# A change to a kernel

A Trainium2 kernel in raw Bass for eight cores. Each change is traced through the code before it is run; then its result is given, and at the end why.

## The inputs

From the reference program:

~~~python
kernel_name = 'mk_rec_standalone_d1_rec_r8_43b0fc'
~~~

The reference program's inputs, by name, type and shape, before any split over the cores:

~~~text
r_dense: float32 [2048, 13]
r_sparse_idx: int32 [2048, 26]
L0_rec_bias: float32 [1, 1]
L0_rec_emb_tables: float32 [26, 12500, 64]
L0_rec_lin_tables: float32 [26, 12500]
L0_rec_Wd: float32 [13, 64]
L0_rec_Wld: float32 [13, 1]
L0_rec_bld: float32 [1]
L0_rec_W1: float32 [1728, 1024]
L0_rec_W2: float32 [1024, 512]
L0_rec_W3: float32 [512, 256]
L0_rec_Wout: float32 [256, 1]
~~~

## The kernel

This version passes the check below.

~~~python
from contextlib import ExitStack
import concourse.bass as bass
from concourse import mybir
F32 = mybir.dt.float32
F32R = mybir.dt.float32r
I32 = mybir.dt.int32
BF16 = mybir.dt.bfloat16
ALU = mybir.AluOpType
ACT = mybir.ActivationFunctionType
AX = mybir.AxisListType
P = 128
CORES = 8
BATCH, FEATURES, VOCAB, DIM, ND = 2048 // CORES, 26, 12500, 64, 13
H1, H2, H3 = 1024, 512, 256
TILES = BATCH // P
ROW = DIM + 1
AUG = ND + 2
FPC = P // DIM
CHUNKS = FEATURES // FPC
PAIR = FPC * ROW
EMB = slice(1, 1 + P)
STEPS = TILES * CHUNKS
BANK = 512
HALVES = H1 // BANK
K2, K3 = H1 // P, H2 // P
PIECE = 2 * P
Q1, Q2 = H1 // PIECE, H2 // PIECE
XRING = 4
STAGES = 4
EARLY = 2
AHEAD = 4
S_SPACED, FILL = 2, 600
DEEP, PLACES = 2, 4
BLOCKS = [(0, 4), (4, 8), (8, 12), (12, 13)]
NB = len(BLOCKS)
PARTS = NB + 1
UNITS = CHUNKS + 1
DENSE_UNIT = 6
UNIT_OF = [c if c < DENSE_UNIT else c + 1 for c in range(CHUNKS)]
W1_PARTS = [(0, 1), (1, 2), (2, 4), (4, 6), (6, 8), (8, 10), (10, 12), (12, 14), (14, 16), (16, 18)]
PART_OF = [next(j for j, (u0, u1) in enumerate(W1_PARTS) if u0 <= u < u1) for u in range(UNITS + 4)]
DENSE_WITH = {8: 0, CHUNKS + 3: 1}
KPU = H1 // H2
ALL_UNITS = UNITS + K2 // KPU
W3_BEHIND = 18
SQUARES_WITH = {CHUNKS + 1: (0, 1), CHUNKS + 2: (2, 3)}
S_HIDDEN1 = CHUNKS
S_LAYER2 = CHUNKS + 1
S_FM = CHUNKS + 2
S_RELU2 = S_LAYER2 + K2
S_LAYER3 = S_RELU2 + 1
FM_SUM, FM_Y = 2, 4
def deepfm(nc, table, idx, dense_t, dense_w, w1, w2, w3, out):
    with ExitStack() as ctx:
        def sb(name, shape, dt):
            return ctx.enter_context(nc.sbuf_tensor(name, shape, dt))
        def sem(name):
            return ctx.enter_context(nc.semaphore(name))
        w1_hi, w1_lo = sb("w1_hi", [P, UNITS, H1], F32R), sb("w1_lo", [P, UNITS, H1], F32R)
        stage = sb("stage", [P, STAGES, H1], F32)
        w2_hi, w2_lo = sb("w2_hi", [P, K2, H2], F32R), sb("w2_lo", [P, K2, H2], F32R)
        w3_all = sb("w3_all", [P, (K3 + 1) * H3], F32)
        w3_sb = w3_all[:, 0:K3 * H3].rearrange("p (k n) -> p k n", n=H3)
        wo = w3_all[:, K3 * H3:]
        raw_idx = sb("raw_idx", [P, TILES, FEATURES], I32)
        feature = sb("feature", [P, TILES, FEATURES], I32)
        table_of = sb("table_of", [P, TILES, FEATURES], F32)
        held_idx = sb("held_idx", [P, TILES, FEATURES], F32)
        rows = sb("rows", [P, TILES, FEATURES], I32)
        emb = sb("emb", [P, TILES, CHUNKS, PAIR], F32)
        ident = sb("ident", [P, P], F32)
        fill = sb("fill", [P, FILL], F32)
        dense = sb("dense", [AUG, BATCH], F32)
        dw = sb("dw", [AUG, P + 1], F32)
        xd = sb("xd", [P, BATCH], F32R)
        x_hi, x_lo = sb("x_hi", [P, XRING, P], F32R), sb("x_lo", [P, XRING, P], F32R)
        hidden1 = sb("hidden1", [P, H1], F32)
        hidden2, products = hidden1[:, 0:H2], hidden1[:, H2:H2 + H3]
        h1_hi, h1_lo = sb("h1_hi", [P, K2, P], F32R), sb("h1_lo", [P, K2, P], F32R)
        h2_t = sb("h2_t", [P, K3, P], F32)
        junk = sb("junk", [P, BANK], BF16)
        part = sb("part", [P, PARTS + 1, PAIR], F32)
        sum_pair = sb("sum_pair", [P, PAIR], F32)
        sum_e = sb("sum_e", [P, DIM], F32)
        linear = sb("linear", [P, TILES], F32)
        sq_parts = sb("sq_parts", [P, TILES, PARTS], F32)
        sq = sb("sq", [P, TILES], F32)
        sum_sq = sb("sum_sq", [P, TILES], F32)
        shallow = sb("shallow", [P, TILES], F32)
        deep = sb("deep", [P, TILES], F32)
        y = sb("y", [P, TILES], F32)
        acc1 = ctx.enter_context(nc.psum_tensor("acc1", [P, TILES, HALVES, BANK], F32))
        late = ctx.enter_context(nc.psum_tensor("late", [P, 2, BANK], F32))
        acc2, acc3 = late[:, 0, :], late[:, 1, :]
        tp = ctx.enter_context(nc.psum_tensor("tp", [P, 2, BANK], F32))
        tpd = tp[:, 1, :]
        s_idx, s_dense = sem("idx_landed"), sem("dense_landed")
        s_w3 = sem("w3_landed")
        s_w1 = [sem(f"w1_landed{j}") for j in range(len(W1_PARTS))]
        s_feature, s_ident, s_zero = sem("feature_numbered"), sem("ident_ready"), sem("part_zeroed")
        s_fill = sem("scratch_filled")
        s_calc, s_rows = sem("rows_chain"), sem("rows_ready")
        s_chunk = [sem(f"chunk_landed{s}") for s in range(STEPS)]
        s_demb, s_xdhi, s_xdlo, s_dpart = (sem("dense_embedded"), sem("xd_hi_ready"), sem("xd_lo_ready"),
                                           sem("dense_sums_copied"))
        s_t, s_xhi, s_xlo, s_xused = sem("transposed"), sem("x_hi_ready"), sem("x_lo_ready"), sem("x_used")
        s_whp, s_whi, s_wlo = sem("w1_hi_in_psum"), sem("w_hi_ready"), sem("w_lo_ready")
        s_sq, s_sums, s_fm = sem("squares_done"), sem("block_sums"), sem("fm_chain")
        s_l1, s_r1a, s_r1v = sem("l1_done"), sem("relu1_act"), sem("relu1_dve")
        s_t1, s_h1hi, s_h1lo = sem("h1_transposed"), sem("h1_hi_ready"), sem("h1_lo_ready")
        s_l2, s_r2a, s_r2v = sem("l2_done"), sem("relu2_act"), sem("relu2_dve")
        s_t2, s_h2a, s_h2v = sem("h2_transposed"), sem("h2_copied_act"), sem("h2_copied_dve")
        s_shallow = sem("shallow_chain")
        s_l3, s_deep, s_y, s_out = sem("l3_done"), sem("deep_ready"), sem("y_ready"), sem("out_landed")
        def xt(s):
            at = s // 2 % (PLACES // 2) * P
            return tp[:, s % 2, at:at + P]
        def piece1_t(t, q):
            if t == 0:
                return acc1[:, 0, q // 2, (q % 2) * PIECE:(q % 2 + 1) * PIECE]
            return tp[:, q, 0:PIECE] if q < 2 else acc1[:, 0, q - 2, 0:PIECE]
        def piece2_t(t, r):
            return acc1[:, 0, r, 0:PIECE] if t == 0 else tp[:, r, 0:PIECE]
        def acc2_half(t, r):
            if t == 0:
                return acc2[:, r * PIECE:(r + 1) * PIECE]
            return (acc2 if r == 0 else acc3)[:, 0:PIECE]
        def acc3_of(t):
            return acc3[:, 0:H3] if t == 0 else acc1[:, 1, 0, 0:H3]
        def unit_parts(u):
            if u < UNITS:
                return w1_hi[:, u, :], w1_lo[:, u, :]
            k = (u - UNITS) * KPU
            return tuple(w[:, k:k + KPU, :].rearrange("p k n -> p (k n)") for w in (w2_hi, w2_lo))
        def rounded(u):
            banks = acc1[:, 1, :, :] if u % 2 == 0 else late[:, :, :]
            return banks.rearrange("p h n -> p (h n)")
        def square_count(t, b):
            return TILES + (NB + 1) * t + b + 1
        def step_done(s):
            t, c = divmod(s, CHUNKS)
            if c == CHUNKS - 1:
                return s_l1, HALVES * (t + 1)
            return s_xused, s - t + 1
        block = ctx.enter_context(nc.Block())
        @block.sync
        def _(sp):
            sp.dma_start(raw_idx[:, :, :], idx.rearrange("(p t) f -> p t f", t=TILES)).then_inc(s_idx, 16)
            for j, (u0, u1) in enumerate(W1_PARTS):
                if u1 > STAGES:
                    sp.wait_ge(s_whi, u1 - STAGES)
                    sp.wait_ge(s_wlo, u1 - STAGES)
                at = u0 % STAGES
                w, first = (w1, 0) if u0 < UNITS else (w2, UNITS)
                sp.dma_start(stage[:, at:at + u1 - u0, :], w[:, (u0 - first) * H1:(u1 - first) * H1].rearrange(
                    "p (u n) -> p u n", n=H1)).then_inc(s_w1[j], 16)
            sp.wait_ge(s_t, W3_BEHIND)
            sp.dma_start(w3_all[:, :], w3).then_inc(s_w3, 16)
            sp.wait_ge(s_y, TILES)
            sp.dma_start(out.rearrange("(p t) o -> p (t o)", t=TILES), y[:, :]).then_inc(s_out, 16)
            sp.wait_ge(s_out, 16)
        @block.gpsimd
        def _(pool):
            pool.iota(feature[:, :, :], pattern=[[0, TILES], [1, FEATURES]], base=0,
                      channel_multiplier=0).then_inc(s_feature, 1)
            pool.memset(ident[:, :], 0.0).then_inc(s_ident, 1)
            pool.wait_ge(s_ident, 1)
            pool.affine_select(out=ident[:, :], in_=ident[:, :], compare_op=ALU.not_equal, fill=1.0, base=0,
                               pattern=[[-1, P]], channel_multiplier=1).then_inc(s_ident, 1)
            pool.wait_ge(s_rows, 1)
            for s in range(STEPS):
                t, c = divmod(s, CHUNKS)
                if s >= AHEAD:
                    pool.wait_ge(s_t, s - AHEAD + 1)
                if s >= S_SPACED:
                    if s > S_SPACED:
                        pool.wait_ge(s_fill, s - S_SPACED)
                    pool.memset(fill[:, :], 0.0).then_inc(s_fill, 1)
                for f in range(FPC):
                    row = rows[:, t, FPC * c + f:FPC * c + f + 1]
                    pool.indirect_dma_start(
                        out=emb[:, t, c, f * ROW:(f + 1) * ROW], out_offset=None, in_=table[:, :],
                        in_offset=bass.IndirectOffsetOnAxis(ap=row, axis=0)).then_inc(s_chunk[s], 16)
        @block.scalar
        def _(act):
            act.dma_start(dw[:, :], dense_w).then_inc(s_dense, 16)
            act.dma_start(dense[:, :], dense_t).then_inc(s_dense, 16)
            def square(before, x, total):
                if before > 0:
                    act.wait_ge(s_sq, before)
                shape = junk[:, 0:x.free_size()]
                if len(x.shape) == 3:
                    shape = shape.rearrange("p (c d) -> p c d", d=x.shape[2])
                nc.scalar.activation(shape, x, ACT.Square, accum_out=total).then_inc(s_sq, 1)
            def dense_squares():
                act.wait_ge(s_dpart, 1)
                for t in range(TILES):
                    square(t, part[:, t * PARTS, ROW:ROW + DIM], sq_parts[:, t, NB:NB + 1])
            def x_step(s):
                act.wait_ge(s_t, s + 1)
                if s >= XRING:
                    act.wait_ge(*step_done(s - XRING))
                nc.scalar.activation(x_hi[:, s % XRING, :], xt(s), ACT.Copy).then_inc(s_xhi, 1)
            def split_weights(u):
                act.wait_ge(s_w1[PART_OF[u]], 16)
                if u >= 2:
                    act.wait_ge(s_wlo, u - 1)
                if u < UNITS:
                    nc.scalar.activation(rounded(u).bitcast(F32R), stage[:, u % STAGES, :],
                                         ACT.Copy).then_inc(s_whp, 1)
                nc.scalar.activation(unit_parts(u)[0], stage[:, u % STAGES, :], ACT.Copy).then_inc(s_whi, 1)
            def block_squares(t, b):
                c0, c1 = BLOCKS[b]
                for cc in range(c0, c1):
                    act.wait_ge(s_chunk[t * CHUNKS + cc], 16 * FPC)
                square(square_count(t, b) - 1, emb[:, t, c0:c1, EMB], sq_parts[:, t, b:b + 1])
            def relu1(t):
                act.wait_ge(s_l1, HALVES * t + 1)
                for q in range(Q1 // 2):
                    nc.scalar.activation(hidden1[:, q * PIECE:(q + 1) * PIECE],
                                         acc1[:, t, 0, q * PIECE:(q + 1) * PIECE], ACT.Relu).then_inc(s_r1a, 1)
            def split1(t):
                for q in range(Q1):
                    act.wait_ge(s_t1, Q1 * t + (q // 2 * 2 + 2 if t == 0 else q + 1))
                    nc.scalar.activation(h1_hi[:, 2 * q:2 * q + 2, :],
                                         piece1_t(t, q).rearrange("p (k n) -> p k n", n=P),
                                         ACT.Copy).then_inc(s_h1hi, 1)
            def relu2(t):
                act.wait_ge(s_l2, 1 if t == 0 else 2)
                nc.scalar.activation(hidden2[:, 0:PIECE], acc2_half(t, 0), ACT.Relu).then_inc(s_r2a, 1)
            def copy2(t):
                act.wait_ge(s_t2, Q2 * t + 1)
                nc.scalar.activation(h2_t[:, 0:2, :], piece2_t(t, 0).rearrange("p (k n) -> p k n", n=P),
                                     ACT.Copy).then_inc(s_h2a, 1)
            def sum_squares(t):
                act.wait_ge(s_fm, FM_SUM * t + 2)
                square(square_count(t, NB) - 1, sum_e[:, :], sum_sq[:, t:t + 1])
            act.wait_ge(s_demb, 1)
            nc.scalar.activation(xd[:, :], tpd[:, 0:BATCH], ACT.Copy).then_inc(s_xdhi, 1)
            split_weights(0)
            dense_squares()
            for u in range(1, EARLY):
                split_weights(u)
            for s in range(STEPS):
                x_step(s)
                if s == S_HIDDEN1 + 1:
                    relu1(0)
                    split1(0)
                if s == S_RELU2 + 1:
                    relu2(0)
                if s == S_RELU2 + 2:
                    copy2(0)
                if s + EARLY < ALL_UNITS:
                    split_weights(s + EARLY)
                for b in SQUARES_WITH.get(s, ()):
                    block_squares(0, b)
                for b, (c0, c1) in enumerate(BLOCKS):
                    if s == CHUNKS + c1 - 1:
                        block_squares(1, b)
                if s == S_FM:
                    sum_squares(0)
            relu1(1)
            split1(1)
            sum_squares(1)
            relu2(1)
            copy2(1)
        @block.vector
        def _(dve):
            def number_rows():
                nc.vector.scalar_tensor_tensor(table_of[:, :, :], raw_idx[:, :, :], 0.0, feature[:, :, :],
                                               ALU.is_lt, ALU.add).then_inc(s_calc, 1)
                nc.vector.tensor_scalar(held_idx[:, :, :], raw_idx[:, :, :], float(VOCAB - 1), float(-VOCAB), ALU.min,
                                        ALU.max).then_inc(s_calc, 1)
                dve.wait_ge(s_calc, 2)
                nc.vector.scalar_tensor_tensor(rows[:, :, :], table_of[:, :, :], float(VOCAB), held_idx[:, :, :],
                                               ALU.mult, ALU.add).then_inc(s_rows, 1)
            def rest(lo, whole, hi):
                return nc.vector.tensor_tensor(lo, whole, hi, ALU.subtract)
            def split_weights(u):
                hi, lo = unit_parts(u)
                if u < UNITS:
                    dve.wait_ge(s_whp, u + 1)
                else:
                    dve.wait_ge(s_whi, u + 1)
                rest(lo, stage[:, u % STAGES, :], rounded(u) if u < UNITS else hi.bitcast(F32)).then_inc(s_wlo, 1)
            def x_step(s):
                dve.wait_ge(s_xhi, s + 1)
                rest(x_lo[:, s % XRING, :], xt(s),
                     x_hi[:, s % XRING, :].bitcast(F32)).then_inc(s_xlo, 1)
            def block_sums(s):
                t, c = divmod(s, CHUNKS)
                for b, (c0, c1) in enumerate(BLOCKS):
                    if c == c1 - 1:
                        for cc in range(c0, c1):
                            dve.wait_ge(s_chunk[t * CHUNKS + cc], 16 * FPC)
                        if t > 0:
                            dve.wait_ge(s_fm, FM_SUM * t)
                        nc.vector.tensor_reduce(part[:, 1 + b, :], emb[:, t, c0:c1, :].rearrange("p c d -> p d c"),
                                                AX.X, ALU.add).then_inc(s_sums, 1)
            def relu1(t):
                dve.wait_ge(s_l1, HALVES * t + 2)
                for q in range(Q1 // 2, Q1):
                    at = (q - Q1 // 2) * PIECE
                    nc.vector.tensor_scalar_max(hidden1[:, q * PIECE:(q + 1) * PIECE],
                                                acc1[:, t, 1, at:at + PIECE], 0.0).then_inc(s_r1v, 1)
            def split1(t):
                for q in range(Q1):
                    dve.wait_ge(s_h1hi, Q1 * t + (q // 2 * 2 + 2 if t == 0 else q + 1))
                    rest(h1_lo[:, 2 * q:2 * q + 2, :], piece1_t(t, q).rearrange("p (k n) -> p k n", n=P),
                         h1_hi[:, 2 * q:2 * q + 2, :].bitcast(F32)).then_inc(s_h1lo, 1)
            def relu2(t):
                if t == 0:
                    dve.wait_ge(s_r2a, 1)
                else:
                    dve.wait_ge(s_l2, 3)
                nc.vector.tensor_scalar_max(hidden2[:, PIECE:2 * PIECE], acc2_half(t, 1), 0.0).then_inc(s_r2v, 1)
            def copy2(t):
                dve.wait_ge(s_t2, Q2 * t + 2)
                nc.vector.tensor_copy(h2_t[:, 2:4, :],
                                      piece2_t(t, 1).rearrange("p (k n) -> p k n", n=P)).then_inc(s_h2v, 1)
            def fm_sums(t):
                dve.wait_ge(s_sums, NB * (t + 1))
                dve.wait_ge(s_zero, 1)
                if t > 0:
                    dve.wait_ge(s_shallow, FM_Y * t)
                nc.vector.tensor_reduce(sum_pair[:, :], part[:, t:t + PARTS, :].rearrange("p n d -> p d n"),
                                        AX.X, ALU.add).then_inc(s_fm, 1)
                dve.wait_ge(s_fm, FM_SUM * t + 1)
                if t > 0:
                    dve.wait_ge(s_sq, square_count(0, NB))
                nc.vector.tensor_tensor(sum_e[:, :], sum_pair[:, 1:1 + DIM], sum_pair[:, ROW:ROW + DIM],
                                        ALU.add).then_inc(s_fm, 1)
            def fm_out(t):
                at = slice(t, t + 1)
                dve.wait_ge(s_sq, square_count(t, NB))
                nc.vector.tensor_reduce(sq[:, at], sq_parts[:, t, :], AX.X, ALU.add).then_inc(s_shallow, 1)
                nc.vector.tensor_tensor(linear[:, at], sum_pair[:, 0:1], sum_pair[:, PAIR - 1:PAIR],
                                        ALU.add).then_inc(s_shallow, 1)
                dve.wait_ge(s_shallow, FM_Y * t + 2)
                nc.vector.tensor_tensor(sq[:, at], sum_sq[:, at], sq[:, at], ALU.subtract).then_inc(s_shallow, 1)
                dve.wait_ge(s_shallow, FM_Y * t + 3)
                nc.vector.scalar_tensor_tensor(shallow[:, at], sq[:, at], 0.5, linear[:, at], ALU.mult,
                                               ALU.add).then_inc(s_shallow, 1)
            def layer4(t):
                dve.wait_ge(s_l3, t + 1)
                if t == 0:
                    dve.wait_ge(s_w3, 16)
                else:
                    dve.wait_ge(s_deep, t)
                nc.vector.scalar_tensor_tensor(products[:, :], acc3_of(t), 0.0, wo[:, :], ALU.max, ALU.mult,
                                               accum_out=deep[:, t:t + 1]).then_inc(s_deep, 1)
                dve.wait_ge(s_deep, t + 1)
                dve.wait_ge(s_shallow, FM_Y * (t + 1))
                nc.vector.tensor_tensor(y[:, t:t + 1], deep[:, t:t + 1], shallow[:, t:t + 1],
                                        ALU.add).then_inc(s_y, 1)
            nc.vector.memset(part[:, 0:PARTS + 1:PARTS, 0:ROW], 0.0).then_inc(s_zero, 1)
            dve.wait_ge(s_feature, 1)
            dve.wait_ge(s_idx, 16)
            number_rows()
            dve.wait_ge(s_xdhi, 1)
            lower = xd[DIM:P, :]
            rest(lower, tpd[DIM:P, 0:BATCH], lower.bitcast(F32)).then_inc(s_xdlo, 1)
            nc.vector.tensor_copy(
                part[:, 0:PARTS + 1:PARTS, ROW:PAIR],
                tpd[:, BATCH:BATCH + TILES * ROW].rearrange("p (t d) -> p t d", d=ROW)).then_inc(s_dpart, 1)
            for u in range(EARLY):
                split_weights(u)
            for s in range(STEPS):
                x_step(s)
                if s == S_HIDDEN1 + 1:
                    relu1(0)
                    split1(0)
                if s == S_RELU2 + 1:
                    relu2(0)
                if s == S_RELU2 + 2:
                    copy2(0)
                if s + EARLY < ALL_UNITS:
                    split_weights(s + EARLY)
                if s == S_LAYER3 + 2:
                    layer4(0)
                block_sums(s)
                if s == S_FM - 1:
                    fm_sums(0)
                if s == S_FM + 2:
                    fm_out(0)
            relu1(1)
            split1(1)
            fm_sums(1)
            fm_out(1)
            relu2(1)
            copy2(1)
            layer4(1)
        @block.tensor
        def _(pe):
            def embed_dense():
                pe.wait_ge(s_dense, 32)
                nc.tensor.matmul(tpd[:, 0:BATCH], dw[:, 0:P], dense[:, :], start=True, stop=True)
                for t in range(TILES):
                    at = BATCH + t * ROW
                    last = nc.tensor.matmul(tpd[:, at:at + ROW], dense[:, t * P:(t + 1) * P], dw[:, DIM:P + 1],
                                            start=True, stop=True)
                last.then_inc(s_demb, 1)
            def dense_products(t):
                if t == 0:
                    pe.wait_ge(s_xdlo, 1)
                    pe.wait_ge(s_whi, DENSE_UNIT + 1)
                    pe.wait_ge(s_wlo, DENSE_UNIT + 1)
                for w in (w1_hi, w1_lo):
                    for half in range(HALVES):
                        nc.tensor.matmul(acc1[:, t, half, :], xd[:, t * P:(t + 1) * P],
                                         w[:, DENSE_UNIT, half * BANK:(half + 1) * BANK], start=False, stop=False,
                                         skip_group_check=True)
            def transpose_chunk(s):
                t, c = divmod(s, CHUNKS)
                pe.wait_ge(s_chunk[s], 16 * FPC)
                if s == 1:
                    pe.wait_ge(s_xdlo, 1)
                    pe.wait_ge(s_dpart, 1)
                if s >= PLACES:
                    pe.wait_ge(s_xlo, s - PLACES + 1)
                nc.tensor.transpose(xt(s), emb[:, t, c, EMB], ident[:, :]).then_inc(s_t, 1)
            def chunk_product(s, x, w, half, start=False, stop=False):
                t, c = divmod(s, CHUNKS)
                return nc.tensor.matmul(acc1[:, t, half, :], x[:, s % XRING, :],
                                        w[:, UNIT_OF[c], half * BANK:(half + 1) * BANK],
                                        start=start, stop=stop, skip_group_check=True)
            def step(s):
                for half in range(HALVES):
                    chunk_product(s, x_hi, w1_hi, half, start=s % CHUNKS == 0)
                if s == 0:
                    transpose_chunk(1)
                if s < CHUNKS:
                    pe.wait_ge(s_wlo, UNIT_OF[s] + 1)
                for half in range(HALVES):
                    chunk_product(s, x_hi, w1_lo, half)
                pe.wait_ge(s_xlo, s + 1)
                for half in range(HALVES):
                    last = chunk_product(s, x_lo, w1_hi, half)
                last.then_inc(s_xused, 1)
                beside(s)
                if s + DEEP < STEPS:
                    transpose_chunk(s + DEEP)
            def last_step(s):
                if s < CHUNKS:
                    pe.wait_ge(s_wlo, UNIT_OF[s] + 1)
                for half in range(HALVES):
                    for w in (w1_hi, w1_lo):
                        chunk_product(s, x_hi, w, half)
                    if half == 0:
                        pe.wait_ge(s_xlo, s + 1)
                    chunk_product(s, x_lo, w1_hi, half, stop=True).then_inc(s_l1, 1)
                if s + DEEP < STEPS:
                    transpose_chunk(s + DEEP)
            def transpose1(t, q):
                if t == 0:
                    pe.wait_ge(s_r1a, Q1 // 2)
                    pe.wait_ge(s_r1v, Q1 // 2)
                elif q < Q1 // 2:
                    pe.wait_ge(s_r1a, Q1 // 2 * t + q + 1)
                else:
                    pe.wait_ge(s_r1v, Q1 // 2 * t + q - Q1 // 2 + 1)
                    pe.wait_ge(s_h2a, 1)
                    pe.wait_ge(s_h2v, 1)
                for k in range(2):
                    at = q * PIECE + k * P
                    last = nc.tensor.transpose(piece1_t(t, q)[:, k * P:(k + 1) * P], hidden1[:, at:at + P],
                                               ident[:, :])
                last.then_inc(s_t1, 1)
            def layer2_products(t, k, at, cols):
                pe.wait_ge(s_h1hi, Q1 * t + k // 2 + 1)
                if t == 0:
                    pe.wait_ge(s_wlo, UNITS + k // KPU + 1)
                for w in (w2_hi, w2_lo):
                    nc.tensor.matmul(at, h1_hi[:, k, :], w[:, k, cols], start=k == 0 and w is w2_hi, stop=False,
                                     skip_group_check=True)
                pe.wait_ge(s_h1lo, Q1 * t + k // 2 + 1)
                last = nc.tensor.matmul(at, h1_lo[:, k, :], w2_hi[:, k, cols], start=False, stop=k == K2 - 1,
                                        skip_group_check=True)
                if k == K2 - 1:
                    last.then_inc(s_l2, 1)
            def layer2_first(k):
                layer2_products(0, k, acc2[:, :], slice(0, H2))
            def layer2_second(r):
                for k in range(K2):
                    layer2_products(1, k, acc2_half(1, r), slice(r * PIECE, (r + 1) * PIECE))
            def transpose2(t, r):
                if r == 0:
                    pe.wait_ge(s_r2a, t + 1)
                else:
                    pe.wait_ge(s_r2v, t + 1)
                for k in range(2):
                    at = r * PIECE + k * P
                    last = nc.tensor.transpose(piece2_t(t, r)[:, k * P:(k + 1) * P], hidden2[:, at:at + P],
                                               ident[:, :])
                last.then_inc(s_t2, 1)
            def layer3(t, r):
                if r == 0:
                    pe.wait_ge(s_h2a, t + 1)
                else:
                    pe.wait_ge(s_h2v, t + 1)
                if t == 0 and r == 0:
                    pe.wait_ge(s_w3, 16)
                for k in (2 * r, 2 * r + 1):
                    last = nc.tensor.matmul(acc3_of(t), h2_t[:, k, :], w3_sb[:, k, :], start=k == 0,
                                            stop=k == K3 - 1)
                if r == Q2 - 1:
                    last.then_inc(s_l3, 1)
            def beside(s):
                if s == S_HIDDEN1:
                    for q in range(Q1):
                        transpose1(0, q)
                if S_LAYER2 <= s < S_LAYER2 + K2:
                    layer2_first(s - S_LAYER2)
                if s == S_RELU2:
                    for r in range(Q2):
                        transpose2(0, r)
                if s == S_LAYER3:
                    for r in range(Q2):
                        layer3(0, r)
            embed_dense()
            pe.wait_ge(s_ident, 2)
            transpose_chunk(0)
            for s in range(STEPS):
                pe.wait_ge(s_xhi, s + 1)
                if s < CHUNKS:
                    pe.wait_ge(s_whi, UNIT_OF[s] + 1)
                if s % CHUNKS == CHUNKS - 1:
                    last_step(s)
                else:
                    step(s)
                if s in DENSE_WITH:
                    dense_products(DENSE_WITH[s])
            for q in range(Q1):
                transpose1(1, q)
            pe.wait_ge(s_deep, 1)
            layer2_second(0)
            layer2_second(1)
            transpose2(1, 0)
            transpose2(1, 1)
            layer3(1, 0)
            layer3(1, 1)
def kernel(**inputs):
    import numpy as np
    import concourse.bacc as bacc
    from concourse.bass_utils import run_bass_kernel_spmd as run
    a = {k: np.asarray(v) for k, v in inputs.items()}
    emb, lin = a["L0_rec_emb_tables"], a["L0_rec_lin_tables"]
    table = np.empty((FEATURES, VOCAB, ROW), np.float32)
    table[0::2, :, 0], table[0::2, :, 1:] = lin[0::2], emb[0::2]
    table[1::2, :, :DIM], table[1::2, :, DIM] = emb[1::2], lin[1::2]
    table = table.reshape(-1, ROW)
    ones = np.ones((CORES * BATCH, AUG - ND), np.float32)
    x = np.concatenate([a["r_dense"], ones], axis=1).reshape(CORES, P, TILES, AUG)
    dense_t = x.transpose(0, 3, 2, 1).reshape(CORES, AUG, BATCH)
    dense_w = np.zeros((AUG, 2 * DIM + 1), np.float32)
    dense_w[:ND, 0:DIM] = a["L0_rec_Wd"]
    dense_w[:ND, DIM:2 * DIM] = a["L0_rec_Wd"]
    dense_w[:ND, 2 * DIM:] = a["L0_rec_Wld"]
    dense_w[ND, 2 * DIM] = a["L0_rec_bld"][0]
    dense_w[ND + 1, 2 * DIM] = a["L0_rec_bias"][0, 0]
    idx = a["r_sparse_idx"].reshape(CORES, BATCH, FEATURES)
    def by_partition(w):
        return np.concatenate(np.split(w, len(w) // P), axis=1)
    w1, w3 = a["L0_rec_W1"], by_partition(a["L0_rec_W3"])
    w3 = np.concatenate([w3, np.repeat(a["L0_rec_Wout"].reshape(1, H3), P, axis=0)], axis=1)
    at = DIM + DENSE_UNIT * P
    units = np.concatenate([w1[DIM:at], w1[0:DIM], w1[0:DIM], w1[at:]])
    shared = {"dense_w": dense_w, "w1": by_partition(units), "w2": by_partition(a["L0_rec_W2"]), "w3": w3}
    cores = [{k: np.ascontiguousarray(v) for k, v in
              {"table": table, "idx": idx[i], "dense_t": dense_t[i], **shared}.items()} for i in range(CORES)]
    nc = bacc.Bacc("TRN2", target_bir_lowering=False, num_devices=CORES)
    args = [nc.dram_tensor(k, v.shape, mybir.dt.from_np(v.dtype), kind="ExternalInput").ap()
            for k, v in cores[0].items()]
    out = nc.dram_tensor("y_out", (BATCH, 1), F32, kind="ExternalOutput").ap()
    deepfm(nc, *args, out)
    results = run(nc, cores, core_ids=list(range(CORES))).results
    return np.concatenate([r["y_out"] for r in results], axis=0)
~~~

## The check

Each version is built for the chip and then run in the instruction-level simulator with its race detector on. The run must end, and the outputs must be finite and agree with the reference within bounds. A version can fail by a data race, a semaphore race, a deadlock, NaN or inf, wrong values, a read of memory that it has not written, or a refusal by the build. The simulator fills memory that was never written with NaN and refuses most reads of bytes that still belong to an earlier tile. The race detector takes semaphore waits and drains, with what follows from them, as order. Queue order serves between TensorE's matmuls and transposes, except in the row-tile case below; on another engine it does not order a compute instruction's write after an earlier compute instruction's read, whatever the distance. It also counts as data races, when nothing orders them, two engines on one PSUM bank and 32-partition quadrant, reads included; two matmuls from different row tiles of one tiling mode into one bank and quadrant; and two Pool instructions in which different Q7 cores both read or both write the same 16 partitions, the cores being counted from each operand's start partition. A wait on an engine's compute instruction covers its earlier compute instructions. Most reads of SBUF or PSUM bytes last written under another tensor's name are refused, padding included.

## Change 1, to the kernel above

~~~diff
--- before.py
+++ after.py
@@ -29,7 +29,7 @@
 STAGES = 4
 EARLY = 2
 AHEAD = 4
-S_SPACED, FILL = 2, 600
+S_SPACED, FILL = 2, 330
 DEEP, PLACES = 2, 4
 BLOCKS = [(0, 4), (4, 8), (8, 12), (12, 13)]
 NB = len(BLOCKS)
@@ -76,6 +76,7 @@
         x_hi, x_lo = sb("x_hi", [P, XRING, P], F32R), sb("x_lo", [P, XRING, P], F32R)
         hidden1 = sb("hidden1", [P, H1], F32)
         hidden2, products = hidden1[:, 0:H2], hidden1[:, H2:H2 + H3]
+        y = hidden1[0:1, H2 + H3:H2 + H3 + BATCH]
         h1_hi, h1_lo = sb("h1_hi", [P, K2, P], F32R), sb("h1_lo", [P, K2, P], F32R)
         h2_t = sb("h2_t", [P, K3, P], F32)
         junk = sb("junk", [P, BANK], BF16)
@@ -88,7 +89,6 @@
         sum_sq = sb("sum_sq", [P, TILES], F32)
         shallow = sb("shallow", [P, TILES], F32)
         deep = sb("deep", [P, TILES], F32)
-        y = sb("y", [P, TILES], F32)
         acc1 = ctx.enter_context(nc.psum_tensor("acc1", [P, TILES, HALVES, BANK], F32))
         late = ctx.enter_context(nc.psum_tensor("late", [P, 2, BANK], F32))
         acc2, acc3 = late[:, 0, :], late[:, 1, :]
@@ -110,11 +110,13 @@
         s_t1, s_h1hi, s_h1lo = sem("h1_transposed"), sem("h1_hi_ready"), sem("h1_lo_ready")
         s_l2, s_r2a, s_r2v = sem("l2_done"), sem("relu2_act"), sem("relu2_dve")
         s_t2, s_h2a, s_h2v = sem("h2_transposed"), sem("h2_copied_act"), sem("h2_copied_dve")
-        s_shallow = sem("shallow_chain")
+        s_shallow, s_yrow = sem("shallow_chain"), sem("y_transposed")
         s_l3, s_deep, s_y, s_out = sem("l3_done"), sem("deep_ready"), sem("y_ready"), sem("out_landed")
         def xt(s):
             at = s // 2 % (PLACES // 2) * P
             return tp[:, s % 2, at:at + P]
+        def yrow(t):
+            return acc1[0:1, 1, 1, 0:P] if t == 0 else acc1[0:1, 0, 0, 0:P]
         def piece1_t(t, q):
             if t == 0:
                 return acc1[:, 0, q // 2, (q % 2) * PIECE:(q % 2 + 1) * PIECE]
@@ -157,7 +159,7 @@
             sp.wait_ge(s_t, W3_BEHIND)
             sp.dma_start(w3_all[:, :], w3).then_inc(s_w3, 16)
             sp.wait_ge(s_y, TILES)
-            sp.dma_start(out.rearrange("(p t) o -> p (t o)", t=TILES), y[:, :]).then_inc(s_out, 16)
+            sp.dma_start(out.rearrange("b o -> o b"), y[:, :]).then_inc(s_out, 16)
             sp.wait_ge(s_out, 16)
         @block.gpsimd
         def _(pool):
@@ -168,15 +170,17 @@
             pool.affine_select(out=ident[:, :], in_=ident[:, :], compare_op=ALU.not_equal, fill=1.0, base=0,
                                pattern=[[-1, P]], channel_multiplier=1).then_inc(s_ident, 1)
             pool.wait_ge(s_rows, 1)
+            fills = 0
             for s in range(STEPS):
                 t, c = divmod(s, CHUNKS)
                 if s >= AHEAD:
                     pool.wait_ge(s_t, s - AHEAD + 1)
-                if s >= S_SPACED:
-                    if s > S_SPACED:
-                        pool.wait_ge(s_fill, s - S_SPACED)
-                    pool.memset(fill[:, :], 0.0).then_inc(s_fill, 1)
                 for f in range(FPC):
+                    if s >= S_SPACED:
+                        if fills > 0:
+                            pool.wait_ge(s_fill, fills)
+                        pool.memset(fill[:, :], 0.0).then_inc(s_fill, 1)
+                        fills += 1
                     row = rows[:, t, FPC * c + f:FPC * c + f + 1]
                     pool.indirect_dma_start(
                         out=emb[:, t, c, f * ROW:(f + 1) * ROW], out_offset=None, in_=table[:, :],
@@ -299,6 +303,8 @@
                                                 AX.X, ALU.add).then_inc(s_sums, 1)
             def relu1(t):
                 dve.wait_ge(s_l1, HALVES * t + 2)
+                if t > 0:
+                    dve.wait_ge(s_deep, t)
                 for q in range(Q1 // 2, Q1):
                     at = (q - Q1 // 2) * PIECE
                     nc.vector.tensor_scalar_max(hidden1[:, q * PIECE:(q + 1) * PIECE],
@@ -349,10 +355,9 @@
                     dve.wait_ge(s_deep, t)
                 nc.vector.scalar_tensor_tensor(products[:, :], acc3_of(t), 0.0, wo[:, :], ALU.max, ALU.mult,
                                                accum_out=deep[:, t:t + 1]).then_inc(s_deep, 1)
-                dve.wait_ge(s_deep, t + 1)
-                dve.wait_ge(s_shallow, FM_Y * (t + 1))
-                nc.vector.tensor_tensor(y[:, t:t + 1], deep[:, t:t + 1], shallow[:, t:t + 1],
-                                        ALU.add).then_inc(s_y, 1)
+            def row_out(t):
+                dve.wait_ge(s_yrow, t + 1)
+                nc.vector.tensor_copy(y[:, t * P:(t + 1) * P], yrow(t)).then_inc(s_y, 1)
             nc.vector.memset(part[:, 0:PARTS + 1:PARTS, 0:ROW], 0.0).then_inc(s_zero, 1)
             dve.wait_ge(s_feature, 1)
             dve.wait_ge(s_idx, 16)
@@ -389,7 +394,9 @@
             fm_out(1)
             relu2(1)
             copy2(1)
+            row_out(0)
             layer4(1)
+            row_out(1)
         @block.tensor
         def _(pe):
             def embed_dense():
@@ -505,6 +512,15 @@
                                             stop=k == K3 - 1)
                 if r == Q2 - 1:
                     last.then_inc(s_l3, 1)
+            def y_row(t, part_of):
+                if part_of is shallow:
+                    pe.wait_ge(s_shallow, FM_Y * (t + 1))
+                else:
+                    pe.wait_ge(s_deep, t + 1)
+                last = nc.tensor.matmul(yrow(t), part_of[:, t:t + 1], ident[:, :],
+                                        start=part_of is shallow, stop=part_of is deep)
+                if part_of is deep:
+                    last.then_inc(s_yrow, 1)
             def beside(s):
                 if s == S_HIDDEN1:
                     for q in range(Q1):
@@ -536,9 +552,13 @@
             layer2_second(0)
             layer2_second(1)
             transpose2(1, 0)
+            y_row(0, shallow)
+            y_row(0, deep)
+            y_row(1, shallow)
             transpose2(1, 1)
             layer3(1, 0)
             layer3(1, 1)
+            y_row(1, deep)
 def kernel(**inputs):
     import numpy as np
     import concourse.bacc as bacc
@@ -550,15 +570,15 @@
     table[1::2, :, :DIM], table[1::2, :, DIM] = emb[1::2], lin[1::2]
     table = table.reshape(-1, ROW)
     ones = np.ones((CORES * BATCH, AUG - ND), np.float32)
-    x = np.concatenate([a["r_dense"], ones], axis=1).reshape(CORES, P, TILES, AUG)
-    dense_t = x.transpose(0, 3, 2, 1).reshape(CORES, AUG, BATCH)
+    x = np.concatenate([a["r_dense"], ones], axis=1).reshape(CORES, TILES, P, AUG)
+    dense_t = x.transpose(0, 3, 1, 2).reshape(CORES, AUG, BATCH)
     dense_w = np.zeros((AUG, 2 * DIM + 1), np.float32)
     dense_w[:ND, 0:DIM] = a["L0_rec_Wd"]
     dense_w[:ND, DIM:2 * DIM] = a["L0_rec_Wd"]
     dense_w[:ND, 2 * DIM:] = a["L0_rec_Wld"]
     dense_w[ND, 2 * DIM] = a["L0_rec_bld"][0]
     dense_w[ND + 1, 2 * DIM] = a["L0_rec_bias"][0, 0]
-    idx = a["r_sparse_idx"].reshape(CORES, BATCH, FEATURES)
+    idx = a["r_sparse_idx"].reshape(CORES, TILES, P, FEATURES).transpose(0, 2, 1, 3).reshape(CORES, BATCH, FEATURES)
     def by_partition(w):
         return np.concatenate(np.split(w, len(w) // P), axis=1)
     w1, w3 = a["L0_rec_W1"], by_partition(a["L0_rec_W3"])
~~~

### Trace

1. Hunks in order.
 - `FILL` goes from 600 to 330, so the Pool scratch `fill` shrinks.
 - `y` becomes `hidden1[0:1, 768:1024]`, and the separate [128, 2] tensor goes away.
 - A semaphore `s_yrow` and a helper `yrow(t)` appear. The helper is row 0 of bank acc1[1][1] for t=0 and of bank acc1[0][0] for t=1.
 - The output DMA reads a [1, 256] row.
 - The Pool memset moves inside the `f` loop, with a counter `fills`.
 - DVE `relu1` gains a wait on `s_deep` for t=1. `layer4` loses two waits and its final add; `row_out` copies PSUM to `y`.
 - PE gains `y_row` matmuls among the tail instructions.
 - On the host, `dense_t` and `idx` are permuted to batch order t*128+p.

2. Host layout. Old rows were p*2+t; new rows are t*128+p. `idx.reshape(CORES, TILES, P, FEATURES).transpose(0, 2, 1, 3)` gives [P, TILES, F]. The kernel reads "(p t) f -> p t f", so partition p of tile t holds row t*128+p. `x.reshape(CORES, TILES, P, AUG).transpose(0, 3, 1, 2)` gives column t*128+p of `dense_t`, and `dense[:, t*P:(t+1)*P]` picks tile t. Both operands agree. `y[:, t*P:(t+1)*P]` puts tile t at the same rows, and "b o -> o b" of (256, 1) is [1, 256], matching `y[:, :]`.

3. Pool loop. At s=0 and 1 there is no memset. At s=2, f=0: `fills` is 0, no wait, memset, fills=1. At f=1: wait 1, memset, fills=2. At s=3, f=0: wait 2. The last trip, s=25, f=1, waits 47 and raises to 48. Each memset is ordered after every earlier one, so the write-after-write on `fill` has its wait, and one engine alone increments `s_fill`. The gathers still add 2 x 16 to `s_chunk[s]`, as the waits for 32 expect. Nobody reads `fill`.

4. Operands of `y_row`. The stationary is `part_of[:, t:t+1]`, [128, 1] F32; the moving operand is `ident`, [128, 128] F32; the output is [1, 128] in one bank at partition 0. The product `lhsT.T @ rhs` gives out[0, n] = part_of[n, t]. The shallow matmul has start=True and the deep one start=False with stop=True, so the sum is shallow + deep. All 128 partitions contract, so no separate row tile arises. `ident` is finished by `s_ident` 2, which PE waited for. The copy in `row_out` takes one PSUM input and writes one SBUF partition from DVE, which is legal.

5. Could another start between the pair clear the bits? The Trainium skill's PSUM page says that a first matmul clears the written bits over its whole bank on the quadrants it writes. For t=0 the two matmuls are adjacent. For t=1, between them run `transpose2(1, 1)`, which writes tp bank 1, and `layer3(1, r)`, which writes acc1[1][0]. `yrow(1)` is acc1[0][0]. No start falls there, so the accumulation stands. The open group lies in its own bank, so it shares no zero region with the group that `layer3` opens.

6. Bank acc1[1][1] before `y_row(0, shallow)`. Its last readers are DVE `relu1(1)`, q=2 and 3, at `acc1[:, t, 1, ...]`. `transpose1(1, 3)` waits `s_r1v` for 2+3-2+1 = 4, earlier on PE, so both reads are complete. ACT's `relu1(1)` reads bank acc1[1][0], a different bank. Later only `row_out(0)` reads this bank, after `s_yrow` 1, and PE never returns to it.

7. Bank acc1[0][0] before `y_row(1, shallow)`. `piece1_t(1, 2)` lies there, read by ACT and DVE in `split1(1)`. `layer2_products` for t=1 waits `s_h1hi` and `s_h1lo` up to 4+3+1 = 8, which covers all four pieces on both engines. `piece2_t(1, r)` is in tp. Closed by those two waits. `row_out(1)` reads it after `s_yrow` 2, with PE's last write the one that raised it.

8. Operands of `y_row` in time. `s_shallow` reaches 4 after `fm_out(0)` and 8 after `fm_out(1)`; the fourth increment of each is the `shallow` write, and the earlier three are waited through or lie earlier on DVE. `s_deep` 1 and 2 follow the `accum_out` writes. The t=1 writes use column 1, so PE's reads of column 0 do not meet them.

9. Now `y` inside `hidden1`. Question: do the `row_out` writes hit columns still being read? Columns 768:1024 are written by `relu1(1)` q=3 and read by `transpose1(1, 3)`. `row_out(0)` writes [0:1, 768:896] after `s_yrow` 1; the incrementing matmul comes after `transpose1(1, 3)` on PE, and a wait on an engine's compute instruction covers its earlier compute instructions. That also orders DVE's own earlier write, since PE waited for `s_r1v` 4. `products` is `hidden1[:, 512:768]`, ending exactly where `y` begins, so `layer4(1)` between the two row copies does not touch `y`.

10. Removed waits in `layer4`. The old `s_deep >= t+1` ordered the `products` write of `layer4(0)`, at s=25, before `relu1(1)` q=2 rewrites 512:768. The new `dve.wait_ge(s_deep, t)` in `relu1` sits before that write. The old `s_shallow >= 4` also guarded `sum_pair` reuse, but `fm_sums(1)` has its own `dve.wait_ge(s_shallow, FM_Y * t)`. `fm_out(1)` works on column 1 of `sq` and `linear`. The `layer4(1)` write to `products` follows `s_l3` 2, hence PE's reads in `transpose1(1, 2)`.

11. Cycles at the tail. The PE order is layer2_second, transpose2(1,0), y_row(0) twice, y_row(1, shallow), transpose2(1,1), layer3, y_row(1, deep). The DVE order is relu1, split1, fm_sums, fm_out, relu2, copy2, row_out(0), layer4(1), row_out(1). `y_row(1, shallow)` needs `fm_out(1)`, which needs `s_sq` 12 from ACT `sum_squares(1)`; ACT reaches it after `split1(1)`, whose input is `transpose1(1, 3)`. DVE reaches `relu2(1)` once `s_l2` is 3, already issued by PE. `copy2(1)` needs `transpose2(1, 1)`, whose waits are the shallow one above and `s_r2v` 2. `row_out(0)` needs work already passed by PE; `layer4(1)` needs `s_l3` 2; `y_row(1, deep)` needs `s_deep` 2 from that; `row_out(1)` needs `s_yrow` 2. The chain runs forward only.

12. Output. `s_y` gets 1 from each `row_out`, both on DVE, and SP waits for TILES = 2 before the DMA reads the 256 values. All are written under the name `hidden1`, as the DMA reads them. SBUF use falls, and one semaphore is added.

13. Weighing: no fault was followed to a failure. The riskiest new access is `row_out(0)` writing over `hidden1[0:1, 768:896]` after PE's transpose of that region; `dve.wait_ge(s_yrow, t + 1)` closes it. A small doubt stays over the group check on the split t=1 pair, but its bank is untouched in between. The forecast is a pass.

Verdict before the run: it passes the check (chance of passing: 90 in 100).

### Result

The version passed the check.

## Why change 1 passed

A near version failed with a data race:

~~~text
PsumBankConflict: PSUM bank conflict (core 0): Activation READ(tp) and the earlier PE WRITE(tp) both use PSUM bank 6, partitions 0-31, and nothing orders them: the earlier instruction is PE instruction #294 and engine Activation is only synchronized with PE instructions through #291.
Prior Instruction I-1307 :  PE Matmult wait:S[shallow_chain]>=8 out=[dt.float32@tp_set+384:[[1024, 1], [1, 128]]] in=[dt.float32@ident_set:[[128, 128], [1, 128]], dt.float32@shallow_set+1:[[2, 128], [1, 1]]] start_tensor_calc=True stop_tensor_calc=False tile_size=(128, 32) tile_position=(0, 0) 
[cut]
~~~

From that version to this one:

~~~diff
--- before.py
+++ after.py
@@ -117,5 +117,5 @@
             return tp[:, s % 2, at:at + P]
         def yrow(t):
-            return acc1[0:1, 1, 1, 0:P] if t == 0 else tp[0:1, 0, BANK - P:]
+            return acc1[0:1, 1, 1, 0:P] if t == 0 else acc1[0:1, 0, 0, 0:P]
         def piece1_t(t, q):
             if t == 0:
~~~

The easiest place to break is where `y_row(1, shallow)` writes. That matmul follows `transpose2(1, 0)` on PE, and nothing holds it until ACT's `copy2(1)` has read that transpose: `copy2(1)` waits only for `s_t2` 3, which `transpose2(1, 0)` itself raises.

The near version put `yrow(1)` in `tp[0:1, 0, BANK - P:]`. `piece2_t(1, 0)` is `tp[:, 0, 0:PIECE]`, so the columns differ but the bank is one. The message names the matmul, with `shallow_chain` at 8 and output `tp_set+384`, against an Activation read of `tp` in bank 6, likely `copy2(1)`. Activation is synchronized through PE #291, and the matmul is #294. That fits a transpose followed by the two `y_row(0, ...)` matmuls.

The deciding rule, given by the check and by the PSUM page, is that two engines on one bank and quadrant need an order, whatever the columns.

Here `acc1[0:1, 0, 0, 0:P]` is a different bank. Its last users before the row are `transpose1(1, 2)` on PE and the ACT and DVE reads in `split1(1)`. PE's `layer2_products` waits for `s_h1hi` and `s_h1lo` reach 8 before `y_row` is issued. Afterwards only `row_out(1)` reads the bank, behind `dve.wait_ge(s_yrow, t + 1)` with 2. A chip run of either version is not run.

The trace in hindsight. The forecast was right. Step 7 decided it: it recounts to 4+3+1 = 8 on both split semaphores and notes that `piece2_t(1, r)` lies in `tp`. Step 5 adds that no start falls in that bank between the two t=1 matmuls. Step 13 ranked the `hidden1` write as riskiest, and step 9 closes that write. The result settles step 13's open doubt: the build and simulator accept the split t=1 accumulation pair.

To carry over. When a new matmul is slipped between existing TensorE instructions, list every other engine's access to the destination's whole bank and quadrant and find a wait that orders each one, even where the columns do not overlap.
